# Relational graph convolution with layer norm, mean aggregation, ReLU and residual

A Trainium2 kernel in raw Bass, and a series of changes to it. Each change is traced through the code, then its result is given.

The kernel walks the node rows in steps of 512 and gives each step a phase: SORT, LINK, MSG, BRIDGE, AGG or ROOT. Every step normalises its rows (Vector statistics, Scalar `deviations` and `norm`), transposes them on the Tensor engine into `psT`, evacuates them on the Scalar engine, multiplies by `W_root` into `psO` and finishes with ReLU and residual on the Vector engine. Beside this, SORT orders the edges by type with permutation matmuls, LINK computes the mean weights, MSG makes the messages per edge tile and AGG sums them per destination. Hand-written semaphores such as `turned`, `hT_ready`, `prods` and `fin` count jobs, `hb_ready` counts split jobs, and `stats`, `std_ready`, `inv_ready` and `ln_ready` count steps. `run_steps` unrolls the start and end of each phase and loops over the middle in turns of four steps, if there are at least two turns.

## The inputs

The reference program's inputs, by name, type and shape:

~~~text
x: float32 [50000, 256]
src: int32 [12500]
dst: int32 [12500]
edge_type_8: int32 [12500]
L0_gnn_W: float32 [8, 256, 256]
L0_gnn_W_root: float32 [256, 256]
L0_gnn_bias: float32 [256]
~~~

## The kernel

This version passes the check below. Parts that the changes do not touch are left out, as marked.

~~~python
from contextlib import ExitStack
import concourse.bass as bass
from concourse import mybir
F32 = mybir.dt.float32
F32R = mybir.dt.float32r
BF16 = mybir.dt.bfloat16
I32 = mybir.dt.int32
ALU = mybir.AluOpType
ACT = mybir.ActivationFunctionType
AX_X = mybir.AxisListType.X
P = 128
UNROLL = 4
DENSE, PAIRS = 4, 2
SLOTS = 4
EDGE = 3
BIG = 1 << 20
EPS = 1e-05
SORT_BLOCKS = 9
SORT, LINK, MSG, BRIDGE, AGG, ROOT = range(6)
EDGES = (MSG, AGG)
SPLIT = {LINK: (0, 1), MSG: (0, 1), BRIDGE: (0, 1), AGG: (0, 1), ROOT: (0, 1)}
def cdiv(a, b):
    return -(-a // b)
def wait(eng, sem, value):
    if not isinstance(value, int) or value > 0:
        eng.wait_ge(sem, value)
class Plan:
    def __init__(self, n, f, e, r):
        self.N, self.F, self.E, self.R = n, f, e, r
        self.GROUP = P * DENSE
        self.STEPS = cdiv(n, self.GROUP)
        self.BLOCK = P - 1
        self.BLOCKS = cdiv(e, self.BLOCK)
        self.TILES = (e + r * (P - 1)) // P
        assert self.TILES % EDGE == 0 and self.BLOCKS % EDGE == 0 and self.BLOCKS % SORT_BLOCKS == 0
        lengths = [self.BLOCKS // SORT_BLOCKS, 4, self.TILES // EDGE, 1, self.BLOCKS // EDGE]
        lengths.append(self.STEPS - sum(lengths))
        assert min(lengths) > 0
        self.first = [sum(lengths[:k]) for k in range(len(lengths) + 1)]
        self.split0 = [sum(n * self.splits_in(k) for k, n in enumerate(lengths[:kind])) for kind in range(len(lengths))]
        self.job0 = [sum(n * self.jobs_in(k) for k, n in enumerate(lengths[:kind])) for kind in range(len(lengths))]
    def kind(self, s):
        return max(k for k in (SORT, LINK, MSG, BRIDGE, AGG, ROOT) if self.first[k] <= s)
    def jobs_in(self, kind):
        return EDGE + PAIRS if kind in EDGES else PAIRS
    def split(self, kind, pair):
        return pair is not None and kind in SPLIT and pair in SPLIT[kind]
    def splits_in(self, kind):
        return sum(self.split(kind, pair) for pair in range(PAIRS))
    def count(self, slot, kinds, before):
        return sum(1 for s in range(before) if s % UNROLL == slot and self.kind(s) in kinds)
class Step:
    def __init__(self, plan, base, turn=None):
        self.plan, self.base, self.turn = plan, base, turn
        self.slot = base % UNROLL
        self.kind = plan.kind(base)
        self.next_kind = plan.kind(base + 1)
    def lin(self, a, c):
        return a * self.base + c if self.turn is None else self.turn * (a * UNROLL) + (a * self.base + c)
    def nth(self, a=1, c=0):
        return self.lin(a, c - a * self.plan.first[self.kind])
    def use(self, scale, c, kinds=range(6)):
        n = self.plan.count(self.slot, kinds, self.base)
        return scale * n + c if self.turn is None else self.turn * scale + (scale * n + c)
    def jobs(self):
        order = [(0, None), (None, 0), (1, None), (None, 1), (None, 2)] if self.kind in EDGES else [(0, None), (1, None)]
        first = Step(self.plan, self.base)
        return [(pos, pair, edge, first.job(pos) % SLOTS) for pos, (pair, edge) in enumerate(order)]
    def job(self, pos, c=0):
        return self.nth(self.plan.jobs_in(self.kind), self.plan.job0[self.kind] + pos + c)
    def last_job(self, c=0):
        return self.job(self.plan.jobs_in(self.kind) - 1, c)
    def nth_split(self, pair, c=0):
        before = sum(self.plan.split(self.kind, q) for q in range(pair))
        return self.nth(self.plan.splits_in(self.kind), self.plan.split0[self.kind] + before + c)
    def back(self, pos, k):
        st = self
        while pos < k:
            if st.turn is None and st.base == 0:
                return None
            st, pos = st.after(-1), pos + len(st.after(-1).jobs())
        return st, pos - k
    def tiles(self):
        return DENSE + EDGE if self.kind in EDGES else DENSE
    def after(self, k):
        return Step(self.plan, self.base + k, self.turn)
def run_steps(eng, plan, body, ends=None):
    for a, b in zip(plan.first[:-1], plan.first[1:]):
        if b <= (ends or plan.STEPS):
            head = a + UNROLL + (b - a) % UNROLL
            turns = (b - UNROLL - head) // UNROLL
            if turns < 2:
                head, turns = b, 0
            for s in range(a, head):
                body(Step(plan, s))
            if turns:
                with eng.Fori(0, turns) as turn:
                    for c in range(UNROLL):
                        body(Step(plan, head + c, turn))
            for s in range(head + UNROLL * turns, b):
                body(Step(plan, s))
def build(nc, x, src, dst, etype, W, W_root, bias, out):
    N, F = x.shape
    R = W.shape[0]
    E = src.shape[0]
    KC = F // P
    pl = Plan(N, F, E, R)
    BLOCK, BLOCKS, TILES, STEPS = pl.BLOCK, pl.BLOCKS, pl.TILES, pl.STEPS
    MSG0, AGG0, ROOT0 = (pl.first[k] for k in (MSG, AGG, ROOT))
    SORT_RING = 2 * SORT_BLOCKS
    COLS = TILES + BLOCKS
    TEVEN = TILES + TILES % 2
    LASTROW = N - pl.GROUP
    PAD = N + 10000
    assert F == 2 * P and PAD + 1 < (1 << 16) and TILES <= P and BLOCKS <= P
    ctx = ExitStack()
    with ctx:
        def sb(name, shape, dt=F32):
            return ctx.enter_context(nc.sbuf_tensor(name, shape, dt))
        early = ExitStack()
        def pre(name, shape, dt=F32):
            return early.enter_context(nc.sbuf_tensor(name, shape, dt))
        def ps(name, shape, dt=F32):
            return ctx.enter_context(nc.psum_tensor(name, shape, dt))
        def sem(name):
            return ctx.enter_context(nc.semaphore(name))
        msgs = nc.dram_tensor("msgs", [TILES * P, F], F32, kind="Internal").ap()
# ... lines 128 to 141 left out
        wcol = sb("wcol", [P, TILES])
        tile_type_i = sb("tile_type_i", [1, TILES], I32)
        need_i = sb("need_i", [1, 2, BLOCKS], I32)
        xin = [sb(f"xin{u}", [P, DENSE, F]) for u in range(UNROLL)]
# ... lines 146 to 182 left out
        types_i = pre("types_i", [P, R], I32)
        types = pre("types", [P, R])
        total = pre("total", [P, 8, R])
        total_i = pre("total_i", [P, 2, R], I32)
# ... lines 187 to 225 left out
        s_gidx = sem("s_gidx")
        s_types = sem("s_types")
        s_need = sem("s_need")
        s_eps = sem("s_eps")
# ... lines 230 to 257 left out
        def node_rows(t, st):
            if st.turn is None:
                r0 = min(st.base * pl.GROUP, LASTROW)
                v = t[r0:r0 + pl.GROUP, :]
            else:
                v = t[bass.ds(st.lin(pl.GROUP, 0), pl.GROUP), :]
            return v.rearrange("(p j) f -> p (j f)", p=P)
        def flat(t):
            return t[:, :, :].rearrange("p a b -> p (a b)")
        @block.sync
        def _(sp):
            LAST = BLOCKS - 1
            TAIL = E - (BLOCK * LAST - 1)
            sp.wait_ge(s_fill, 3)
            n_list = 0
            for row, lst, width in ((rowd_i, dst, P + 1), (rows_i, src, P), (rowt_i, etype, P)):
                body = bass.AP(tensor=lst.tensor, offset=BLOCK - 1, ap=[[BLOCK, LAST - 1], [1, width]])
                sp.dma_start(row[1:LAST, 0:width], body).then_inc(s_list, 16)
                sp.dma_start(row[0:1, 1:width],
# ... lines 277 to 282 left out
            for u in range(UNROLL):
                sp.dma_start(flat(xin[u]), node_rows(x, Step(pl, u))).then_inc(x_in[u], 16)
            for k in range(KC):
                sp.dma_start(wr_sb[:, k, :], W_root[k * P:(k + 1) * P, :]).then_inc(s_w, 16)
                sp.dma_start(w_sb[:, k * R * F:(k + 1) * R * F].rearrange("p (r o) -> p r o", r=R),
                             W[:, k * P:(k + 1) * P, :].rearrange("r p o -> p r o")).then_inc(s_w, 16)
            def relay(st):
                sp.wait_ge(x_out[st.slot], st.use(16, 16))
                sp.sem_inc(rows_out, 1)
            def body(st):
                u = st.slot
                pos = 2 if st.kind in EDGES else 1
                sp.wait_ge(fin, st.job(pos, 1))
                last = st.turn is None and st.base == STEPS - 1
                if last:
                    relay(st.after(-1))
                sp.dma_start(node_rows(out, st), flat(xout[u % 2])).then_inc(x_out[u], 16)
                if st.turn is not None or st.base + UNROLL < STEPS:
                    sp.dma_start(flat(xin[u]), node_rows(x, st.after(UNROLL))).then_inc(x_in[u], 16)
                if st.kind == MSG:
                    sp.wait_ge(fin, st.job(4, 1))
                    sp.dma_start(msgs[bass.ds(st.nth(EDGE * P), EDGE * P), :].rearrange("(k p) f -> p k f", k=EDGE),
                                 mbuf[u][:, :, :]).then_inc(m_out[u], 16)
                if not last and not (st.turn is None and st.base == 0):
                    relay(st.after(-1))
# ... lines 308 to 310 left out
        def _(pool):
# ... lines 312 to 332 left out
            def slot_indices(slot, cols):
                nc.gpsimd.tensor_copy(slot[:, :], cols).then_inc(idx_ready, 1)
            def gather_x(st):
                u = st.slot
                for k in range(EDGE):
                    nc.gpsimd.indirect_dma_start(
                        out=xg[u][:, k, :], out_offset=None, in_=x[:, :],
                        in_offset=bass.IndirectOffsetOnAxis(ap=gslot[u][:, k:k + 1], axis=0)).then_inc(g_in[u], 16)
            def gather_m(st):
                u = st.slot
                for k in range(EDGE):
                    nc.gpsimd.indirect_dma_start(
                        out=mbuf[u][:, k, :], out_offset=None, in_=msgs[:, :],
                        in_offset=bass.IndirectOffsetOnAxis(ap=mslot[u][:, k:k + 1], axis=0)).then_inc(m_in[u], 16)
            order = [("x", s) for s in range(MSG0, MSG0 + UNROLL)]
            for s in range(MSG0, ROOT0):
# ... lines 349 to 354 left out
            def copies(rows, st):
                n = order.index((rows, st.base)) + 1
                return n if st.turn is None else st.turn * (UNROLL * (2 if st.kind == AGG else 1)) + n
            def edge_cols(st):
                return bass.ds(st.nth(EDGE, 0 if st.kind == MSG else TILES), EDGE)
            def fetch_x(st):
                slot_indices(gslot[st.slot], gidx[:, edge_cols(st)])
                if st.kind == AGG:
                    nc.gpsimd.tensor_copy(eslot[st.slot][:, :], cole[:, bass.ds(st.nth(EDGE), EDGE)]).then_inc(e_slot, 1)
                pool.wait_ge(idx_ready, copies("x", st))
                pool.sem_inc(fetches, 1)
                gather_x(st)
            def fetch_m(st):
                slot_indices(mslot[st.slot], midx[:, bass.ds(st.nth(EDGE), EDGE)])
                pool.wait_ge(idx_ready, copies("m", st))
                pool.sem_inc(fetches, 1)
                gather_m(st)
# ... lines 372 to 374 left out
            def body(st):
                nxt = st.after(UNROLL)
                if st.kind < MSG:
                    return
                if nxt.kind in EDGES:
                    pool.wait_ge(fin, st.last_job(1))
                    fetch_x(nxt)
                if st.turn is None and st.base + 1 == pl.first[MSG + 1]:
                    for u in range(UNROLL):
                        pool.wait_ge(m_out[u], 16 * pl.count(u, (MSG,), STEPS))
                    for s in range(AGG0, AGG0 + UNROLL):
                        fetch_m(Step(pl, s))
                if st.kind == AGG and nxt.kind == AGG:
                    fetch_m(nxt)
            run_steps(pool, pl, body, ends=ROOT0)
            pool.wait_ge(s_need, 1)
            for b in range(BLOCKS):
                if b % EDGE == 0:
                    pool.wait_ge(fin, Step(pl, AGG0 + b // EDGE).last_job(1))
                steps_needed = nc.gpsimd.value_load(need_i[0:1, 1, b:b + 1], min_val=1, max_val=STEPS)
                pool.wait_ge(rows_out, steps_needed)
# ... lines 396 to 401 left out
        def _(act):
            act.wait_ge(s_eps, 1)
            def deviations(st):
                n = st.tiles()
                act.wait_ge(stats, st.lin(1, 1))
                nc.scalar.activation(std[:, 0:n], mv[:, 0:n, 1], ACT.Sqrt, bias=eps[:, 0:1]).then_inc(std_ready, 1)
# ... lines 408 to 423 left out
            def evacuate(st, j):
                pos, pair, edge, v = j
                act.wait_ge(turned, st.job(pos, 1))
                wait(act, prods, st.job(pos, 1 - SLOTS))
                n = KC if pair is None else 2 * KC
                into = hT_a if pl.split(st.kind, pair) else hT
                nc.scalar.activation(into[v][:, 0:n, :], psT[v % 2][:, 0:n, :], ACT.Copy).then_inc(hT_ready, 1)
            def body(st):
                jobs, left = st.jobs(), STEPS if st.turn is not None else STEPS - st.base
                for i, j in enumerate(jobs):
                    evacuate(st, j)
                    if i + 2 < len(jobs):
                        norm(st, jobs[i + 2])
                    elif left > 1:
                        nxt = st.after(1)
                        norm(nxt, nxt.jobs()[i + 2 - len(jobs)])
                if left > 2:
                    deviations(st.after(2))
            act.wait_ge(s_w, 16 * 2 * KC)
            nc.scalar.activation(wr_a[:, :, :], wr_sb[:, :, :], ACT.Copy).then_inc(wa_ready, 1)
            for s in range(2):
                deviations(Step(pl, s))
                if s == 0:
                    for j in Step(pl, 0).jobs()[:2]:
                        norm(Step(pl, 0), j)
            run_steps(act, pl, body)
        @block.vector
        def _(dve):
            chain = [0]
            def link(ins):
                chain[0] += 1
                ins.then_inc(s_c, 1)
                dve.wait_ge(s_c, chain[0])
            V = nc.vector
            pe_done = [0]
            def from_pe():
                pe_done[0] += 1
                dve.wait_ge(s_pp, pe_done[0])
            def to_pe(ins):
                ins.then_inc(s_pv, 1)
            def bn(st, tiles):
                u = st.slot
                for t in tiles:
                    if t == 0:
                        dve.wait_ge(x_in[u], st.use(16, 16))
                    if t == DENSE:
                        dve.wait_ge(g_in[u], st.use(16 * EDGE, 16 * EDGE, EDGES))
                    tile = xin[u][:, t, :] if t < DENSE else xg[u][:, t - DENSE, :]
                    ins = V.bn_stats(raw[:, t, :], tile)
                return ins
            def aggregate(st):
                n = st.tiles()
                for t in range(n):
                    ins = V.bn_aggr(mv[:, t, :], raw[:, t, :])
                ins.then_inc(stats, 1)
            def scales(st):
                u, n = st.slot, st.tiles()
                dve.wait_ge(std_ready, st.lin(1, 1))
                V.reciprocal(rstd[u][:, 0:n], std[:, 0:n]).then_inc(inv_ready, 1)
                dve.wait_ge(inv_ready, st.lin(1, 1))
                ins = V.scalar_tensor_tensor(out=nmean[u][:, 0:n], in0=mv[:, 0:n, 0], scalar=-1.0,
                                             in1=rstd[u][:, 0:n], op0=ALU.mult, op1=ALU.mult)
                if st.kind == AGG:
                    ins.then_inc(nm_ready, 1)
                    dve.wait_ge(nm_ready, st.nth(1, 1))
                    V.memset(rstd[u][0:1, DENSE:DENSE + EDGE], 0.0)
                    ins = V.memset(nmean[u][0:1, DENSE:DENSE + EDGE], 0.0)
                ins.then_inc(ln_ready, 1)
            def statistics(s):
                bn(Step(pl, s), range(DENSE)).then_inc(bn_raw, 1)
                dve.wait_ge(bn_raw, s + 1)
                aggregate(Step(pl, s))
            dve.wait_ge(s_pool, 9)
            link(V.tensor_copy(iota_f[:, :], iota_i[:, :]))
            link(V.tensor_copy(types[:, :], types_i[:, :]))
            dve.wait_ge(s_list, 16 * 9)
            link(V.tensor_copy(rowd[:, :], rowd_i[:, :]))
# ... lines 501 to 507 left out
            link(V.memset(rowo[:, 0:1], float(BIG)))
            link(V.tensor_scalar(rowg[:, :], rowd[:, 0:P], float(N - 1), None, ALU.min))
            link(V.scalar_tensor_tensor(out=rowk[:, :], in0=rowt[:, :], scalar=65536.0, in1=rowd[:, 0:P],
                                        op0=ALU.mult, op1=ALU.add))
            link(V.tensor_scalar(rowk[:, :], rowk[:, :], 1.0, None, ALU.add))
            tb = rowt[:, 1:P].rearrange("b (a j) -> b a j", a=1).broadcast_to([BLOCKS, R, BLOCK])
            yb = types[0:BLOCKS, :].rearrange("b (r a) -> b r a", a=1).broadcast_to([BLOCKS, R, BLOCK])
            link(V.tensor_tensor(onehot[:, :, :], tb, yb, ALU.is_equal))
            link(V.tensor_tensor_scan(flat(rank), flat(notfirst), flat(onehot), 0.0, ALU.mult, ALU.add))
# ... lines 517 to 535 left out
            statistics(0)
            scales(Step(pl, 0))
            from_pe()
            link(V.tensor_scalar(total[:, 1, :], psP[:, 16:16 + R], float(P - 1), None, ALU.add))
# ... lines 540 to 560 left out
            for i, (row, col) in enumerate(((rowd, cold), (rowe, cole), (rows, cols_), (rowk, colk),
# ... lines 562 to 565 left out
                from_pe()
                V.tensor_copy(col if i == 6 else col[:, :], turned_rows[i % 2][:, 0:BLOCKS]).then_inc(s_pv, 1)
            def one_hot_tiles(b):
                wait(dve, s_perm, b - SORT_RING + 1)
                for c, val in enumerate((cols_, colk)):
                    ins = V.tensor_scalar(tiles2[:, b % SORT_RING, c, :], iota_f[:, 0:TEVEN], colq[:, b:b + 1],
                                          val[:, b:b + 1], ALU.is_equal, ALU.mult)
                ins.then_inc(s_tile, 1)
            def take_keys():
                dve.wait_ge(s_perm, BLOCKS)
                V.tensor_copy(gidx[:, 0:TILES], psR[:, 0:TILES]).then_inc(s_gidx, 1)
                to_pe(V.tensor_copy(keyc[:, :], psR[:, TEVEN:TEVEN + TILES]))
                qb = iota_f[0:1, 0:TILES].rearrange("a (r q) -> a r q", r=1).broadcast_to([1, R - 1, TILES])
                eb = total[0:1, 3, 0:R - 1].rearrange("a (r q) -> a r q", q=1).broadcast_to([1, R - 1, TILES])
                link(V.tensor_tensor(begun[:, :, :], qb, eb, ALU.is_ge))
                link(V.tensor_reduce(tile_type[:, :], begun[:, :, :].rearrange("a r q -> a q r"), AX_X, ALU.add))
                V.tensor_copy(tile_type_i[:, :], tile_type[:, :]).then_inc(s_types, 1)
            def run_lengths():
                from_pe()
                link(V.tensor_copy(keyr[:, :], psP[0:TILES, 0:P]))
                link(V.memset(same[:, :], 0.0))
                link(V.tensor_tensor(same[:, 1:P], keyr[:, 1:P], keyr[:, 0:P - 1], ALU.is_equal))
                link(V.tensor_tensor_scan(runf[:, :], same[:, 0:P], ones[0:TILES, :], 0.0, ALU.mult, ALU.add))
                link(V.tensor_scalar(gate[:, :], same[:, 1:P + 1], -1.0, 1.0, ALU.mult, ALU.add))
                link(V.tensor_tensor(gate[:, :], gate[:, :], runf[:, :], ALU.mult))
                link(V.tensor_tensor_scan(runt[:, ::-1], same[:, P:0:-1], gate[:, ::-1], 0.0, ALU.mult, ALU.add))
                to_pe(V.tensor_copy(same[:, 0:1], same[:, 0:1]))
            def join_runs():
# ... lines 594 to 596 left out
                T = TILES
# ... lines 598 to 612 left out
            def run_weights():
                from_pe()
                link(V.tensor_copy(carryc[:, :], psP[0:TILES, 0:2]))
                for key_col, c in ((0, 0), (P - 1, 1)):
                    link(V.tensor_scalar(gate[:, :], keyr[:, :], keyr[:, key_col:key_col + 1], carryc[:, c:c + 1],
                                         ALU.is_equal, ALU.mult))
                    link(V.tensor_tensor(runt[:, :], runt[:, :], gate[:, :], ALU.add))
                link(V.tensor_scalar(runt[:, :], runt[:, :], 1.0, None, ALU.max))
                to_pe(V.reciprocal(runf[:, :], runt[:, :]))
            def take_weights():
                from_pe()
                link(V.tensor_copy(wcol[:, :], psP[:, 0:TILES]))
            def steps_needed():
                from_pe()
                link(V.tensor_copy(need[:, 0, :], psP[0:1, 0:BLOCKS]))
                link(V.tensor_copy(need_i[:, 0, :], need[:, 0, :]))
                link(V.tensor_scalar(need_i[:, 1, :], need_i[:, 0, :], 9, None, ALU.arith_shift_right))
                link(V.tensor_scalar(need[:, 0, :], need[:, 0, :], float(LASTROW), None, ALU.is_ge))
                link(V.tensor_copy(need[:, 1, :], need_i[:, 1, :]))
                link(V.tensor_tensor(need[:, 1, :], need[:, 1, :], need[:, 0, :], ALU.add))
                link(V.tensor_scalar(need[:, 1, :], need[:, 1, :], 1.0, float(STEPS), ALU.add, ALU.min))
                V.tensor_copy(need_i[:, 1, :], need[:, 1, :]).then_inc(s_need, 1)
            links = (take_keys, run_lengths, join_runs, run_weights)
            def select(st):
                u = st.slot
                dve.wait_ge(spread, st.nth(1, 1))
                d = cold[:, bass.ds(st.nth(EDGE), EDGE)].rearrange("p (k a) -> p k a", a=1).broadcast_to([P, EDGE, P])
                V.tensor_tensor(smat[u % 2][:, :, :], psR[:, 0:EDGE * P].rearrange("p (k e) -> p k e", k=EDGE), d,
                                ALU.is_equal).then_inc(s_ready, 1)
            def split(st, j):
                pos, pair, edge, v = j
                if pl.split(st.kind, pair):
                    dve.wait_ge(hT_ready, st.job(pos, 1))
                    wait(dve, prods, st.job(pos, 1 - SLOTS))
                    V.tensor_tensor(hT_b[v % 2][:, :, :], psT[v % 2][:, :, :], hT_a[v][:, :, :].bitcast(F32),
                                    ALU.subtract).then_inc(hb_ready, 1)
            def finish(st, j):
                nxt, p = (st, j[0] + 1) if j[0] + 1 < len(st.jobs()) else (st.after(1), 0)
                if not (st.turn is None and st.base == STEPS - 1 and p == 0):
                    split(nxt, nxt.jobs()[p])
                pos, pair, edge, v = j
                u = st.slot
                dve.wait_ge(prods, st.job(pos, 1))
                if pair is not None:
                    if pair == 0:
                        if not (st.turn is None and st.base < 2):
                            old = st.after(-2)
                            dve.wait_ge(x_out[old.slot], old.use(16, 16))
                    V.scalar_tensor_tensor(out=xout[u % 2][:, 2 * pair:2 * pair + 2, :], in0=psO[v][:, :, :],
                                           scalar=0.0, in1=xin[u][:, 2 * pair:2 * pair + 2, :],
                                           op0=ALU.max, op1=ALU.add).then_inc(fin, 1)
                elif st.kind == MSG:
                    if edge == 0:
                        wait(dve, m_out[u], st.use(16, 0, (MSG,)))
                    V.tensor_scalar(mbuf[u][:, edge, :], psO[v][:, 0, :],
                                    wcol[:, bass.ds(st.nth(EDGE, edge), 1)], None, ALU.mult).then_inc(fin, 1)
                else:
                    nxt = st if edge + 1 < EDGE else st.after(1)
                    k = (edge + 1) % EDGE
                    if not (st.turn is None and st.base == ROOT0 - 1 and edge == EDGE - 1):
                        if k == 0:
                            dve.wait_ge(m_in[nxt.slot], nxt.use(16 * EDGE, 16 * EDGE, (AGG,)))
                        V.tensor_copy(mbuf[nxt.slot][0:1, k, :], psO[v][0:1, 0, :]).then_inc(carry, 1)
                    V.scalar_tensor_tensor(out=orow[:, bass.ds(st.nth(EDGE, edge), 1), :]
                                           .rearrange("p a f -> p (a f)"), in0=psO[v][:, 0, :],
                                           scalar=0.0, in1=xg[u][:, edge, :],
                                           op0=ALU.max, op1=ALU.add).then_inc(fin, 1)
            def body(st):
                jobs, left = st.jobs(), STEPS if st.turn is not None else STEPS - st.base
                nxt, far = st.after(1), st.after(2)
                if st.turn is None and st.base == AGG0:
                    dve.wait_ge(m_in[st.slot], 16 * EDGE)
                    V.memset(mbuf[st.slot][0:1, 0, :], 0.0).then_inc(carry, 1)
                if left > 1:
                    scales(nxt)
                more = range(DENSE, far.tiles()) if left > 2 else ()
                if st.kind not in EDGES:
                    sort = (range((st.base + 1) * SORT_BLOCKS, min((st.base + 2) * SORT_BLOCKS, BLOCKS))
                            if st.kind == SORT else ())
                    for b in sort[:SORT_BLOCKS // 2]:
                        one_hot_tiles(b)
                    if left > 2:
                        ins = bn(far, range(0, DENSE))
                        if more:
                            ins = bn(far, more)
                        ins.then_inc(bn_raw, 1)
                        dve.wait_ge(bn_raw, far.lin(1, 1))
                    finish(st, jobs[0])
                    if left > 2:
                        aggregate(far)
                    if st.kind == LINK:
                        links[st.nth()]()
                    for b in sort[SORT_BLOCKS // 2:]:
                        one_hot_tiles(b)
                    finish(st, jobs[1])
                    if nxt.kind == AGG:
                        select(nxt)
                    if st.kind == BRIDGE and st.nth() == 0:
                        steps_needed()
                    return
                finish(st, jobs[0])
                if st.turn is None and st.base == MSG0:
                    take_weights()
                ins = bn(far, range(0, DENSE))
                finish(st, jobs[1])
                if nxt.kind == AGG:
                    select(nxt)
                if more:
                    ins = bn(far, more)
                ins.then_inc(bn_raw, 1)
                dve.wait_ge(bn_raw, far.lin(1, 1))
                finish(st, jobs[2])
                aggregate(far)
                finish(st, jobs[3])
                finish(st, jobs[4])
            for b in range(SORT_BLOCKS):
                one_hot_tiles(b)
            statistics(1)
            dve.wait_ge(wa_ready, 1)
            V.tensor_tensor(wr_b[:, :, :], wr_sb[:, :, :], wr_a[:, :, :].bitcast(F32), ALU.subtract).then_inc(wb_ready, 1)
            run_steps(dve, pl, body)
        @block.tensor
        def _(pe):
            MM = nc.tensor.matmul
            ready = [0]
            def from_dve():
                ready[0] += 1
                pe.wait_ge(s_pv, ready[0])
            pe.wait_ge(s_pool, 9)
            from_dve()
            rowtot = total[0:BLOCKS, 0, :]
            MM(psP[0:BLOCKS, 0:R], upper[0:BLOCKS, 0:BLOCKS], rowtot, start=True, stop=True)
            MM(psP[:, 16:16 + R], ones[0:BLOCKS, :], rowtot, start=True, stop=True).then_inc(s_pp, 1)
            from_dve()
            for i, row in enumerate((rowd, rowe, rows, rowk, rowpf[:, 0, :], rowpf[:, 1, :], rowg, rowp, rowo)):
                if i >= 2:
                    from_dve()
                nc.tensor.transpose(turned_rows[i % 2][:, 0:BLOCKS], row[:, 0:P], ident[0:BLOCKS, 0:BLOCKS]).then_inc(s_pp, 1)
            from_dve()
            from_dve()
            def permute(b):
                pe.wait_ge(s_lane, b + 1)
                pe.wait_ge(s_tile, b + 1)
                MM(psR[:, 0:2 * TEVEN], lanes[:, b % SORT_RING, :],
                   tiles2[:, b % SORT_RING, :, :].rearrange("p a q -> p (a q)"),
                   start=(b == 0), stop=(b == BLOCKS - 1)).then_inc(s_perm, 1)
            def turn_keys():
                from_dve()
                nc.tensor.transpose(psP[0:TILES, 0:P], keyc[:, :], ident[:, :]).then_inc(s_pp, 1)
            def turn_ends():
                from_dve()
                for c, col in enumerate((keyr[:, 0:1], keyr[:, P - 1:P], runf[:, P - 1:P], runt[:, 0:1])):
                    ins = nc.tensor.transpose(psR[0:1, c * TILES:(c + 1) * TILES], col, ident[0:TILES, 0:TILES])
                ins.then_inc(s_pp, 1)
            def turn_carries():
                from_dve()
                for c in range(2):
                    ins = MM(psP[0:TILES, c:c + 1], link_row[:, 4 + c, 0:TILES], ones[0:1, 0:1], start=True, stop=True)
                ins.then_inc(s_pp, 1)
            def turn_weights():
                from_dve()
                nc.tensor.transpose(psP[:, 0:TILES], runf[:, :], ident[0:TILES, 0:TILES]).then_inc(s_pp, 1)
            def turn_last_dst():
                nc.tensor.transpose(psP[0:1, 0:BLOCKS], rowd[:, P - 1:P],
                                    ident[0:BLOCKS, 0:BLOCKS]).then_inc(s_pp, 1)
            links = (turn_keys, turn_ends, turn_carries, turn_weights)
            pe.wait_ge(s_w, 16 * 2 * KC)
            def turn(st, j):
                pos, pair, edge, v = j
                pe.wait_ge(normed, st.job(pos, 1))
                wait(pe, hT_ready, st.job(pos, 1 - 2))
                before = st.back(pos, 2)
                if before:
                    step, p = before
                    pair_before = step.jobs()[p][1]
                    if pl.split(step.kind, pair_before):
                        pe.wait_ge(hb_ready, step.nth_split(pair_before, 1))
                for t in range(1 if pair is None else 2):
                    for k in range(KC):
                        ins = nc.tensor.transpose(psT[v % 2][:, t * KC + k, :], h[v][:, t, k * P:(k + 1) * P], ident[:, :])
                ins.then_inc(turned, 1)
            def spread_dst(st):
                if not (st.turn is None and st.base == AGG0):
                    pe.wait_ge(s_ready, st.nth())
                pe.wait_ge(e_slot, st.nth(1, 1))
                for k in range(EDGE):
                    e = eslot[st.slot][:, k:k + 1]
                    ins = nc.tensor.transpose(psR[:, k * P:(k + 1) * P], e.broadcast_to([P, P]), ident[:, :])
                ins.then_inc(spread, 1)
            def product(st, j):
                pos, pair, edge, v = j
                if pair is None and st.kind == MSG:
                    if st.turn is None and st.base == MSG0 and edge == 0:
                        pe.wait_ge(s_types, 1)
                    r = nc.tensor.value_load(tile_type_i[0:1, bass.ds(st.nth(EDGE, edge), 1)], min_val=0, max_val=R - 1)
                pe.wait_ge(hT_ready, st.job(pos, 1))
                wait(pe, fin, st.job(pos, 1 - SLOTS))
                if pair is not None:
                    MM(psO[v][:, :, :].rearrange("p a f -> p (a f)"), ones3[:, :],
                       bias_rows[:, :, :].rearrange("p a f -> p (a f)"), start=True, stop=False, skip_group_check=True)
                    if pl.split(st.kind, pair):
                        if st.turn is None and pos == 0 and st.base == pl.first[LINK]:
                            pe.wait_ge(wb_ready, 1)
                        terms = ((hT_a, wr_a), (hT_a, wr_b), (hT_b, wr_a))
                    else:
                        terms = ((hT, wr_sb),)
                    for i, (left, right) in enumerate(terms):
                        if i == 2:
                            pe.wait_ge(hb_ready, st.nth_split(pair, 1))
                        for t in range(2):
                            for k in range(KC):
                                ins = MM(psO[v][:, t, :], left[v % len(left)][:, t * KC + k, :], right[:, k, :], start=False,
                                         stop=(i == len(terms) - 1 and t == 1 and k == KC - 1), skip_group_check=True)
                elif st.kind == MSG:
                    for k in range(KC):
                        ins = MM(psO[v][:, 0, :], hT[v][:, k, :], w_sb[:, bass.ds(r * F + k * R * F, F)],
                                 start=(k == 0), stop=(k == KC - 1))
                else:
                    u = st.slot
                    MM(psO[v][:, 0, :], ones3_agg[:, :], bias_rows[:, 0, :], start=True, stop=False)
                    for k in range(KC):
                        MM(psO[v][:, 0, :], hT[v][:, k, :], wr_sb[:, k, :], start=False, stop=False)
                    if edge == 0:
                        pe.wait_ge(s_ready, st.nth(1, 1))
                        pe.wait_ge(m_in[u], st.use(16 * EDGE, 16 * EDGE, (AGG,)))
                    pe.wait_ge(carry, st.nth(EDGE, edge + 1))
                    ins = MM(psO[v][:, 0, :], smat[u % 2][:, edge, :], mbuf[u][:, edge, :], start=False, stop=True)
                ins.then_inc(prods, 1)
            def body(st):
                jobs = st.jobs()
                turn(st, jobs[0])
                if not (st.turn is None and st.base == 0):
                    prev = st.after(-1)
                    product(prev, prev.jobs()[-1])
                if st.kind == SORT:
                    sort = range(st.base * SORT_BLOCKS, (st.base + 1) * SORT_BLOCKS)
                    for b in sort[:SORT_BLOCKS // 2]:
                        permute(b)
                for a, b in zip(jobs[1:], jobs[:-1]):
                    turn(st, a)
                    product(st, b)
                    if st.turn is None and b[0] == 0 and pl.first[LINK] < st.base <= MSG0:
                        links[st.base - pl.first[LINK] - 1]()
                    if st.kind == BRIDGE and st.nth() == 0:
                        turn_last_dst()
                    if a[0] == min(2, len(jobs) - 1) and st.next_kind == AGG:
                        spread_dst(st.after(1))
                if st.kind == SORT:
                    for b in sort[SORT_BLOCKS // 2:]:
                        permute(b)
            run_steps(pe, pl, body)
            last = Step(pl, STEPS - 1)
            product(last, last.jobs()[-1])
_INS = ["x", "src", "dst", "edge_type_8", "L0_gnn_W", "L0_gnn_W_root", "L0_gnn_bias"]
def kernel(**inputs):
    import numpy as _np
    import concourse.bacc as _bacc
    from concourse import mybir as _mybir
    from concourse.bass_utils import run_bass_kernel_spmd as _run
    nc = _bacc.Bacc("TRN2", target_bir_lowering=False, num_devices=1)
    arrays, args = {}, []
    for name in _INS:
        a = _np.ascontiguousarray(inputs[name])
        arrays[f"in_{name}_dram"] = a
        args.append(nc.dram_tensor(f"in_{name}_dram", a.shape, _mybir.dt.from_np(a.dtype), kind="ExternalInput").ap())
    out = nc.dram_tensor("out_dram", inputs["x"].shape, _mybir.dt.float32, kind="ExternalOutput").ap()
    build(nc, *args, out)
    r = _run(nc, [arrays], core_ids=[0])
    return r.results[0]["out_dram"]
~~~

## The check

Each version is built for the chip and then run in the instruction-level simulator with its race detector on. The run must end, and the outputs must be finite and agree with the reference within bounds. A version can fail by a data race (a PSUM bank conflict among them), a semaphore race, a deadlock, NaN or inf, wrong values, a read of memory that it has not written, or a refusal by the build. The simulator fills memory that was never written with NaN and refuses most reads of bytes that still belong to an earlier tile.

## Change 1, to the kernel above

~~~diff
--- before.py
+++ after.py
@@ -33,7 +33,7 @@
         self.BLOCKS = cdiv(e, self.BLOCK)
         self.TILES = (e + r * (P - 1)) // P
         assert self.TILES % EDGE == 0 and self.BLOCKS % EDGE == 0 and self.BLOCKS % SORT_BLOCKS == 0
-        lengths = [self.BLOCKS // SORT_BLOCKS, 4, self.TILES // EDGE, 1, self.BLOCKS // EDGE]
+        lengths = [self.BLOCKS // SORT_BLOCKS, 3, self.TILES // EDGE, 1, self.BLOCKS // EDGE]
         lengths.append(self.STEPS - sum(lengths))
         assert min(lengths) > 0
         self.first = [sum(lengths[:k]) for k in range(len(lengths) + 1)]
@@ -646,10 +646,11 @@
                     wait(dve, prods, st.job(pos, 1 - SLOTS))
                     V.tensor_tensor(hT_b[v % 2][:, :, :], psT[v % 2][:, :, :], hT_a[v][:, :, :].bitcast(F32),
                                     ALU.subtract).then_inc(hb_ready, 1)
-            def finish(st, j):
+            def split_after(st, j):
                 nxt, p = (st, j[0] + 1) if j[0] + 1 < len(st.jobs()) else (st.after(1), 0)
                 if not (st.turn is None and st.base == STEPS - 1 and p == 0):
                     split(nxt, nxt.jobs()[p])
+            def finish(st, j):
                 pos, pair, edge, v = j
                 u = st.slot
                 dve.wait_ge(prods, st.job(pos, 1))
@@ -683,8 +684,6 @@
                 if st.turn is None and st.base == AGG0:
                     dve.wait_ge(m_in[st.slot], 16 * EDGE)
                     V.memset(mbuf[st.slot][0:1, 0, :], 0.0).then_inc(carry, 1)
-                if left > 1:
-                    scales(nxt)
                 more = range(DENSE, far.tiles()) if left > 2 else ()
                 if st.kind not in EDGES:
                     sort = (range((st.base + 1) * SORT_BLOCKS, min((st.base + 2) * SORT_BLOCKS, BLOCKS))
@@ -697,23 +696,29 @@
                             ins = bn(far, more)
                         ins.then_inc(bn_raw, 1)
                         dve.wait_ge(bn_raw, far.lin(1, 1))
-                    finish(st, jobs[0])
+                    split_after(st, jobs[0])
                     if left > 2:
                         aggregate(far)
+                    finish(st, jobs[0])
                     if st.kind == LINK:
                         links[st.nth()]()
                     for b in sort[SORT_BLOCKS // 2:]:
                         one_hot_tiles(b)
+                    if left > 2:
+                        scales(far)
+                    split_after(st, jobs[1])
                     finish(st, jobs[1])
                     if nxt.kind == AGG:
                         select(nxt)
                     if st.kind == BRIDGE and st.nth() == 0:
                         steps_needed()
                     return
+                split_after(st, jobs[0])
                 finish(st, jobs[0])
                 if st.turn is None and st.base == MSG0:
                     take_weights()
                 ins = bn(far, range(0, DENSE))
+                split_after(st, jobs[1])
                 finish(st, jobs[1])
                 if nxt.kind == AGG:
                     select(nxt)
@@ -721,13 +726,18 @@
                     ins = bn(far, more)
                 ins.then_inc(bn_raw, 1)
                 dve.wait_ge(bn_raw, far.lin(1, 1))
+                split_after(st, jobs[2])
                 finish(st, jobs[2])
                 aggregate(far)
+                split_after(st, jobs[3])
                 finish(st, jobs[3])
+                scales(far)
+                split_after(st, jobs[4])
                 finish(st, jobs[4])
             for b in range(SORT_BLOCKS):
                 one_hot_tiles(b)
             statistics(1)
+            scales(Step(pl, 1))
             dve.wait_ge(wa_ready, 1)
             V.tensor_tensor(wr_b[:, :, :], wr_sb[:, :, :], wr_a[:, :, :].bitcast(F32), ALU.subtract).then_inc(wb_ready, 1)
             run_steps(dve, pl, body)
~~~

The change shortens the LINK phase from four steps to three, pulls `split_after` out of `finish`, and has the Vector engine run `scales` two steps ahead instead of one. Two things are to be checked: whether every function in both `links` tuples still runs before `take_weights` reads `psP`, and whether the `std_ready` wait in `scales(far)` can always be met by `deviations` on the Scalar engine.

On the Vector engine `links[st.nth()]()` now runs entries 0, 1 and 2 of four, so `run_weights` is never issued. On the Tensor engine `pl.first[LINK] < st.base <= MSG0` admits three steps, so `turn_keys`, `turn_ends` and `turn_carries` run and `turn_weights` does not. The lost `run_weights` held one `from_pe()` and the lost `turn_weights` one `s_pp` increment. The counts still agree, and the wait in `take_weights` passes on the increment of `turn_carries`.

`take_weights` then copies `psP[:, 0:TILES]`, all 128 partitions. `turn_keys` wrote `psP[0:TILES, 0:P]` and `turn_carries` wrote `psP[0:TILES, 0:2]`. The setup matmuls reach `psP[0:BLOCKS, 0:R]` and `psP[:, 16:16 + R]`, and the setup transposes into `turned_rows` reach `psP[:, 0:BLOCKS]`. BLOCKS is 99 and TILES is 105, so columns 99 to 104 of partitions 105 to 127 are in none of these ranges. The transpose that fills `psP[:, 0:TILES]` belongs to `turn_weights`.

`scales(far)` waits for `deviations(far)`, which waits for `stats` from `aggregate(far)`, issued earlier in the same Vector body. The Scalar evacuations ahead of it rest on splits already issued, so that wait is met. Execution reaches `MSG0`, where the copy reads part of `psP` that was never written.

Verdict: it reads memory that it has not written, or goes out of bounds.

Result: the version read memory that it had not written, or went out of bounds.

~~~text
RuntimeError: Attempt to read data for psum tensor psP (id: 8) accessed memory that's partially uninitialized
~~~

## Change 2, to the kernel above

~~~diff
--- before.py
+++ after.py
@@ -15,7 +15,7 @@
 EDGE = 3
 BIG = 1 << 20
 EPS = 1e-05
-SORT_BLOCKS = 9
+SORT_BLOCKS = 11
 SORT, LINK, MSG, BRIDGE, AGG, ROOT = range(6)
 EDGES = (MSG, AGG)
 SPLIT = {LINK: (0, 1), MSG: (0, 1), BRIDGE: (0, 1), AGG: (0, 1), ROOT: (0, 1)}
@@ -87,8 +87,8 @@
 def run_steps(eng, plan, body, ends=None):
     for a, b in zip(plan.first[:-1], plan.first[1:]):
         if b <= (ends or plan.STEPS):
-            head = a + UNROLL + (b - a) % UNROLL
-            turns = (b - UNROLL - head) // UNROLL
+            head = a + UNROLL
+            turns = (min(b, plan.STEPS - 1) - UNROLL - head) // UNROLL
             if turns < 2:
                 head, turns = b, 0
             for s in range(a, head):
@@ -646,10 +646,11 @@
                     wait(dve, prods, st.job(pos, 1 - SLOTS))
                     V.tensor_tensor(hT_b[v % 2][:, :, :], psT[v % 2][:, :, :], hT_a[v][:, :, :].bitcast(F32),
                                     ALU.subtract).then_inc(hb_ready, 1)
-            def finish(st, j):
+            def split_after(st, j):
                 nxt, p = (st, j[0] + 1) if j[0] + 1 < len(st.jobs()) else (st.after(1), 0)
                 if not (st.turn is None and st.base == STEPS - 1 and p == 0):
                     split(nxt, nxt.jobs()[p])
+            def finish(st, j):
                 pos, pair, edge, v = j
                 u = st.slot
                 dve.wait_ge(prods, st.job(pos, 1))
@@ -683,8 +684,6 @@
                 if st.turn is None and st.base == AGG0:
                     dve.wait_ge(m_in[st.slot], 16 * EDGE)
                     V.memset(mbuf[st.slot][0:1, 0, :], 0.0).then_inc(carry, 1)
-                if left > 1:
-                    scales(nxt)
                 more = range(DENSE, far.tiles()) if left > 2 else ()
                 if st.kind not in EDGES:
                     sort = (range((st.base + 1) * SORT_BLOCKS, min((st.base + 2) * SORT_BLOCKS, BLOCKS))
@@ -697,23 +696,29 @@
                             ins = bn(far, more)
                         ins.then_inc(bn_raw, 1)
                         dve.wait_ge(bn_raw, far.lin(1, 1))
-                    finish(st, jobs[0])
+                    split_after(st, jobs[0])
                     if left > 2:
                         aggregate(far)
+                    finish(st, jobs[0])
                     if st.kind == LINK:
                         links[st.nth()]()
                     for b in sort[SORT_BLOCKS // 2:]:
                         one_hot_tiles(b)
+                    if left > 2:
+                        scales(far)
+                    split_after(st, jobs[1])
                     finish(st, jobs[1])
                     if nxt.kind == AGG:
                         select(nxt)
                     if st.kind == BRIDGE and st.nth() == 0:
                         steps_needed()
                     return
+                split_after(st, jobs[0])
                 finish(st, jobs[0])
                 if st.turn is None and st.base == MSG0:
                     take_weights()
                 ins = bn(far, range(0, DENSE))
+                split_after(st, jobs[1])
                 finish(st, jobs[1])
                 if nxt.kind == AGG:
                     select(nxt)
@@ -799,12 +804,13 @@
                     e = eslot[st.slot][:, k:k + 1]
                     ins = nc.tensor.transpose(psR[:, k * P:(k + 1) * P], e.broadcast_to([P, P]), ident[:, :])
                 ins.then_inc(spread, 1)
-            def product(st, j):
+            def load_type(st, edge):
+                return nc.tensor.value_load(tile_type_i[0:1, bass.ds(st.nth(EDGE, edge), 1)], min_val=0, max_val=R - 1)
+            def product(st, j, types):
                 pos, pair, edge, v = j
-                if pair is None and st.kind == MSG:
-                    if st.turn is None and st.base == MSG0 and edge == 0:
-                        pe.wait_ge(s_types, 1)
-                    r = nc.tensor.value_load(tile_type_i[0:1, bass.ds(st.nth(EDGE, edge), 1)], min_val=0, max_val=R - 1)
+                if pair is None and st.kind == MSG and edge not in types:
+                    types[edge] = load_type(st, edge)
+                r = types.get(edge)
                 pe.wait_ge(hT_ready, st.job(pos, 1))
                 wait(pe, fin, st.job(pos, 1 - SLOTS))
                 if pair is not None:
@@ -818,6 +824,10 @@
                         terms = ((hT, wr_sb),)
                     for i, (left, right) in enumerate(terms):
                         if i == 2:
+                            if st.kind == MSG and pair == 0:
+                                if st.turn is None and st.base == MSG0:
+                                    pe.wait_ge(s_types, 1)
+                                types.update((e, load_type(st, e)) for e in range(EDGE - 1))
                             pe.wait_ge(hb_ready, st.nth_split(pair, 1))
                         for t in range(2):
                             for k in range(KC):
@@ -839,18 +849,18 @@
                     ins = MM(psO[v][:, 0, :], smat[u % 2][:, edge, :], mbuf[u][:, edge, :], start=False, stop=True)
                 ins.then_inc(prods, 1)
             def body(st):
-                jobs = st.jobs()
+                jobs, types = st.jobs(), {}
                 turn(st, jobs[0])
                 if not (st.turn is None and st.base == 0):
                     prev = st.after(-1)
-                    product(prev, prev.jobs()[-1])
+                    product(prev, prev.jobs()[-1], {})
                 if st.kind == SORT:
                     sort = range(st.base * SORT_BLOCKS, (st.base + 1) * SORT_BLOCKS)
                     for b in sort[:SORT_BLOCKS // 2]:
                         permute(b)
                 for a, b in zip(jobs[1:], jobs[:-1]):
                     turn(st, a)
-                    product(st, b)
+                    product(st, b, types)
                     if st.turn is None and b[0] == 0 and pl.first[LINK] < st.base <= MSG0:
                         links[st.base - pl.first[LINK] - 1]()
                     if st.kind == BRIDGE and st.nth() == 0:
@@ -862,7 +872,7 @@
                         permute(b)
             run_steps(pe, pl, body)
             last = Step(pl, STEPS - 1)
-            product(last, last.jobs()[-1])
+            product(last, last.jobs()[-1], {})
 _INS = ["x", "src", "dst", "edge_type_8", "L0_gnn_W", "L0_gnn_W_root", "L0_gnn_bias"]
 def kernel(**inputs):
     import numpy as _np
~~~

The change raises `SORT_BLOCKS` to 11, repositions the `run_steps` loops, separates `split_after` from `finish`, moves `scales`, and loads tile types ahead through `load_type`. Two things are to be checked: whether `types` gives each MSG product the type of its own tile, and whether every step gets one `scales` and every split job one `split`, as the counts of `inv_ready`, `ln_ready` and `hb_ready` require.

`SPLIT` gives MSG pair 0 three terms, so at `i == 2` the product of job 0 loads the types of edges 0 and 1 into this body's `types`. Jobs 1 and 3 take them. Edge 2 is issued in the next body with `{}` and loads its own type through `load_type(prev, 2)`. Each product gets its tile's type.

`statistics(1)` ends with `aggregate`, whose `bn_aggr` reads `raw[:, t, :]`. The old `scales(nxt)` at the top of step 0 waited for `std_ready` of 2, which follows `stats` of 2. That call is gone, and nothing calls `scales` for step 1. What remains before `bn(far)` is `wa_ready`, incremented ahead of both `deviations`; `s_perm` waits for at most 15 - 22 + 1 = -6, which `wait` skips; and `x_in[2]`, a load.

So `bn(far)` of step 0 writes `raw[:, 0, :]` with no semaphore behind the read in `aggregate`. A second fault comes later in the same body: `scales(far)` for step 2 needs `inv_ready` of 3 and makes only the second increment. Edge steps also never split the following pair 0. The race on `raw` is met first.

Verdict: it fails with a data race.

Result: the version failed with a data race.

~~~text
RaceCondition: Single-core race (core 0)
WRITE(raw) without proper synchronization with prior op READ(raw) which is DVE instruction #98, but this WRITE is only synchronized with DVE instructions through #97.
Prior Instruction I-4456 : DVE BNStatsAggregate wait:S[bn_raw]>=2 out=[dt.float32@mv_set:[[14, 128], [1, 2]]] in=[dt.float32@raw_set:[[42, 128], [1, 6]]] 
Current Instruction I-4473 : DVE BNStats wait:S[x_in2]>=16 out=[dt.float32@raw_set:[[42, 128], [1, 6]]] in=[dt.float32@xin2_set:[[1024, 128], [1, 256]]] 
~~~

## Change 3, to the kernel above

~~~diff
--- before.py
+++ after.py
@@ -799,12 +799,10 @@
                     e = eslot[st.slot][:, k:k + 1]
                     ins = nc.tensor.transpose(psR[:, k * P:(k + 1) * P], e.broadcast_to([P, P]), ident[:, :])
                 ins.then_inc(spread, 1)
-            def product(st, j):
+            def load_type(st, edge):
+                return nc.tensor.value_load(tile_type_i[0:1, bass.ds(st.nth(EDGE, edge), 1)], min_val=0, max_val=R - 1)
+            def product(st, j, r=None):
                 pos, pair, edge, v = j
-                if pair is None and st.kind == MSG:
-                    if st.turn is None and st.base == MSG0 and edge == 0:
-                        pe.wait_ge(s_types, 1)
-                    r = nc.tensor.value_load(tile_type_i[0:1, bass.ds(st.nth(EDGE, edge), 1)], min_val=0, max_val=R - 1)
                 pe.wait_ge(hT_ready, st.job(pos, 1))
                 wait(pe, fin, st.job(pos, 1 - SLOTS))
                 if pair is not None:
@@ -839,18 +837,24 @@
                     ins = MM(psO[v][:, 0, :], smat[u % 2][:, edge, :], mbuf[u][:, edge, :], start=False, stop=True)
                 ins.then_inc(prods, 1)
             def body(st):
-                jobs = st.jobs()
+                jobs, last_type, types = st.jobs(), None, {}
+                prev = st.after(-1) if st.base else None
+                if st.kind == MSG:
+                    if st.turn is None and st.base == MSG0:
+                        pe.wait_ge(s_types, 1)
+                    types = {edge: load_type(st, edge) for edge in range(EDGE - 1)}
+                if prev and prev.kind == MSG:
+                    last_type = load_type(prev, EDGE - 1)
                 turn(st, jobs[0])
                 if not (st.turn is None and st.base == 0):
-                    prev = st.after(-1)
-                    product(prev, prev.jobs()[-1])
+                    product(prev, prev.jobs()[-1], last_type)
                 if st.kind == SORT:
                     sort = range(st.base * SORT_BLOCKS, (st.base + 1) * SORT_BLOCKS)
                     for b in sort[:SORT_BLOCKS // 2]:
                         permute(b)
                 for a, b in zip(jobs[1:], jobs[:-1]):
                     turn(st, a)
-                    product(st, b)
+                    product(st, b, types.get(b[2]))
                     if st.turn is None and b[0] == 0 and pl.first[LINK] < st.base <= MSG0:
                         links[st.base - pl.first[LINK] - 1]()
                     if st.kind == BRIDGE and st.nth() == 0:
~~~

The change moves the Tensor engine's tile-type loads from `product` to the start of each step and passes the loaded values into `product`. Two things are to be checked: whether the earlier `s_types` wait at `MSG0` can be met without work the Tensor engine has yet to issue, and whether `last_type` and `types` give each edge product its own tile's type, across step and loop boundaries included.

`s_types` is incremented at the end of `take_keys`, which the Vector engine runs at LINK step 0, four steps before `MSG0`. `take_keys` follows `finish(st, jobs[0])` of that step and waits for `s_perm` of `BLOCKS`; its other waits are on its own `s_c`. All permutes are issued in the SORT bodies, and the product of that job 0 in the body of LINK step 0. When the Tensor engine meets the wait at `MSG0`, its postponed work is the last product of the last LINK step and `turn_weights`, neither of which `take_keys` needs. The wait is met.

`types` holds edges 0 and 1 of `st`, and `types.get(b[2])` hands them to jobs 1 and 3; pair jobs get `None` and do not use it. Edge 2 is outside `jobs[:-1]` and is issued in the next body with `load_type(prev, EDGE - 1)`, the BRIDGE body included. The index is 3 × (step - `MSG0`) + edge, and each turn adds 12. Loops start at least four steps into the phase, so `prev` keeps its kind. Every edge product reads its own tile's type.

Verdict: it passes the check.

Result: the version passed the check.

## Change 4, to the kernel above

~~~diff
--- before.py
+++ after.py
@@ -87,8 +87,8 @@
 def run_steps(eng, plan, body, ends=None):
     for a, b in zip(plan.first[:-1], plan.first[1:]):
         if b <= (ends or plan.STEPS):
-            head = a + UNROLL + (b - a) % UNROLL
-            turns = (b - UNROLL - head) // UNROLL
+            head = a + UNROLL
+            turns = (min(b, plan.STEPS - 1) - UNROLL - head) // UNROLL
             if turns < 2:
                 head, turns = b, 0
             for s in range(a, head):
@@ -646,10 +646,11 @@
                     wait(dve, prods, st.job(pos, 1 - SLOTS))
                     V.tensor_tensor(hT_b[v % 2][:, :, :], psT[v % 2][:, :, :], hT_a[v][:, :, :].bitcast(F32),
                                     ALU.subtract).then_inc(hb_ready, 1)
-            def finish(st, j):
+            def split_after(st, j):
                 nxt, p = (st, j[0] + 1) if j[0] + 1 < len(st.jobs()) else (st.after(1), 0)
                 if not (st.turn is None and st.base == STEPS - 1 and p == 0):
                     split(nxt, nxt.jobs()[p])
+            def finish(st, j):
                 pos, pair, edge, v = j
                 u = st.slot
                 dve.wait_ge(prods, st.job(pos, 1))
@@ -683,8 +684,6 @@
                 if st.turn is None and st.base == AGG0:
                     dve.wait_ge(m_in[st.slot], 16 * EDGE)
                     V.memset(mbuf[st.slot][0:1, 0, :], 0.0).then_inc(carry, 1)
-                if left > 1:
-                    scales(nxt)
                 more = range(DENSE, far.tiles()) if left > 2 else ()
                 if st.kind not in EDGES:
                     sort = (range((st.base + 1) * SORT_BLOCKS, min((st.base + 2) * SORT_BLOCKS, BLOCKS))
@@ -697,23 +696,29 @@
                             ins = bn(far, more)
                         ins.then_inc(bn_raw, 1)
                         dve.wait_ge(bn_raw, far.lin(1, 1))
-                    finish(st, jobs[0])
+                    split_after(st, jobs[0])
                     if left > 2:
                         aggregate(far)
+                    finish(st, jobs[0])
                     if st.kind == LINK:
                         links[st.nth()]()
                     for b in sort[SORT_BLOCKS // 2:]:
                         one_hot_tiles(b)
+                    if left > 2:
+                        scales(far)
+                    split_after(st, jobs[1])
                     finish(st, jobs[1])
                     if nxt.kind == AGG:
                         select(nxt)
                     if st.kind == BRIDGE and st.nth() == 0:
                         steps_needed()
                     return
+                split_after(st, jobs[0])
                 finish(st, jobs[0])
                 if st.turn is None and st.base == MSG0:
                     take_weights()
                 ins = bn(far, range(0, DENSE))
+                split_after(st, jobs[1])
                 finish(st, jobs[1])
                 if nxt.kind == AGG:
                     select(nxt)
@@ -721,13 +726,18 @@
                     ins = bn(far, more)
                 ins.then_inc(bn_raw, 1)
                 dve.wait_ge(bn_raw, far.lin(1, 1))
+                split_after(st, jobs[2])
                 finish(st, jobs[2])
                 aggregate(far)
+                split_after(st, jobs[3])
                 finish(st, jobs[3])
+                scales(far)
+                split_after(st, jobs[4])
                 finish(st, jobs[4])
             for b in range(SORT_BLOCKS):
                 one_hot_tiles(b)
             statistics(1)
+            scales(Step(pl, 1))
             dve.wait_ge(wa_ready, 1)
             V.tensor_tensor(wr_b[:, :, :], wr_sb[:, :, :], wr_a[:, :, :].bitcast(F32), ALU.subtract).then_inc(wb_ready, 1)
             run_steps(dve, pl, body)
~~~

The change starts each `run_steps` loop a fixed `UNROLL` steps into its phase, separates `split_after` from `finish`, and runs `scales` two steps ahead. Two things are to be checked: whether every looped step and its `after(UNROLL)` stay within one phase, so that `copies`, `use` and `nth` count correctly, and whether `aggregate(far)` and `scales(far)` reuse `mv` and `std` only after their earlier readers finish.

Looped steps run from `a + UNROLL` up to b - 5, because `turns` divides `min(b, plan.STEPS - 1) - UNROLL - head` by 4. So `after(UNROLL)` is at most b - 1 and `after(-2)` at least a + 2, all in one phase. A turn adds one step per slot to `use`, four steps to `nth`, and 4 or 8 to `copies`; 20 or 8 jobs leave `% SLOTS` unchanged. In ROOT the `min` keeps `after(UNROLL)` at STEPS - 2 or below, so `LASTROW` is met only unrolled. SORT, which uses `st.base` directly, has at most 14 steps, gets at most one turn and is unrolled.

`aggregate(far)` rewrites `mv`. Its Scalar reader, `deviations(nxt)`, ended before `scales(nxt)` passed `std_ready`. Its Vector reader in `scales(nxt)` precedes `bn(far)`, and the `bn_raw` wait stands between; the Trainium skill's "PSUM — Partial Sum Buffer" calls the Vector queue strict FIFO. `std` is rewritten by `deviations(far)` after `stats` from `aggregate(far)`, which follows the `inv_ready` wait on `reciprocal`. Each `finish` has one `split_after`, and each step one `scales`. Both reuses are ordered.

Verdict: it passes the check.

Result: the version passed the check.
